# Background layer-norm of the second token half: first 512 columns split into fp16 hi/lo pairs during chunk 0 and loaded straight into the X operand rows

A Trainium2 kernel in raw Bass for eight cores, reviewed for correctness before it was run.

## The reference

~~~python
import numpy as np
import jax
import jax.numpy as jnp
def _softmax(x, axis=-1):
    return jax.nn.softmax(x, axis=axis)
def _gelu(x):
    return jax.nn.gelu(x, approximate=True)
def _silu(x):
    return jax.nn.silu(x)
def _sigmoid(x):
    return jax.nn.sigmoid(x)
def _layernorm(x, axis=-1, eps=1e-5):
    m = jnp.mean(x, axis=axis, keepdims=True)
    v = jnp.var(x, axis=axis, keepdims=True)
    return (x - m) / jnp.sqrt(v + eps)
def _scatter_add(tgt, idx, src, axis=0):
    return tgt.at[idx].add(src)
def _segment_sum(src, seg, n):
    return jax.ops.segment_sum(src, seg, n)
kernel_name = 'mk_prb_d1_jaxref_2048_7d9f79'
def setup_inputs(seed: int = 0):
    np.random.seed(seed)
    _w = jnp.asarray
    def _L0_attn_setup():
        import jax, jax.numpy as jnp
        import numpy as np
        C = 8.0
        B, S, D = (4, 4096, 2048)
        key = jax.random.key(seed)
        k1, k2, k3, k4 = jax.random.split(key, 4)
        x = jax.random.normal(k1, (B, S, D), dtype=jnp.float32)
        std = 1.0 / np.sqrt(D)
        Wa = jax.random.normal(k2, (D, D), dtype=jnp.float32) * std
        Wx = jax.random.normal(k3, (D, D), dtype=jnp.float32) * std
        ba = jnp.zeros((D,), dtype=jnp.float32)
        bx = jnp.zeros((D,), dtype=jnp.float32)
        u = jax.random.uniform(k4, (D,), minval=0.9, maxval=0.999, dtype=jnp.float32)
        Lam = -jnp.log(u ** (-1.0 / C) - 1.0)
        return {'x': x, 'Wa': Wa, 'Wx': Wx, 'ba': ba, 'bx': bx, 'Lam': Lam}
    _L0_attn_in = _L0_attn_setup()
    def _L0_ffn_setup():
        import jax, jax.numpy as jnp
        import numpy as np
        RANK = 64
        SCALING = 1.0 / RANK
        TEMPERATURE = 1.0
        key = jax.random.key(seed)
        k_x, k_a, k_b, k_w = jax.random.split(key, 4)
        B_, S, D = (4, 2048, 2048)
        E, R, O = (8, RANK, 2048)
        x = jax.random.normal(k_x, (B_, S, D), dtype=jnp.float32)
        A = jax.random.normal(k_a, (E, R, D), dtype=jnp.float32) * (1.0 / np.sqrt(D))
        Bw = jax.random.normal(k_b, (E, O, R), dtype=jnp.float32) * 0.02
        Wr = jax.random.normal(k_w, (E, D), dtype=jnp.float32) * (1.0 / np.sqrt(D))
        br = jnp.zeros((E,), dtype=jnp.float32)
        return {'x': x, 'A': A, 'B': Bw, 'Wr': Wr, 'br': br}
    _L0_ffn_in = _L0_ffn_setup()
    _d = {
        "L0_attn_x": _L0_attn_in["x"],
        "L0_attn_Wa": _L0_attn_in["Wa"],
        "L0_attn_Wx": _L0_attn_in["Wx"],
        "L0_attn_ba": _L0_attn_in["ba"],
        "L0_attn_bx": _L0_attn_in["bx"],
        "L0_attn_Lam": _L0_attn_in["Lam"],
        "L0_ffn_A": _L0_ffn_in["A"],
        "L0_ffn_B": _L0_ffn_in["B"],
        "L0_ffn_Wr": _L0_ffn_in["Wr"],
        "L0_ffn_br": _L0_ffn_in["br"],
    }
    _x0 = _d["L0_attn_x"]
    _d["L0_attn_x"] = jax.random.normal(jax.random.fold_in(jax.random.key(seed), 1), (8, 2048, 2048), dtype=_x0.dtype)
    del _x0
    return _d
def reference(L0_attn_x, L0_attn_Wa, L0_attn_Wx, L0_attn_ba, L0_attn_bx, L0_attn_Lam, L0_ffn_A, L0_ffn_B, L0_ffn_Wr, L0_ffn_br):
    def _L0_attn_ref(x, Wa, Wx, ba, bx, Lam):
        import jax, jax.numpy as jnp
        import numpy as np
        C = 8.0
        B, S, D = (4, 4096, 2048)
        r = jax.nn.sigmoid(jnp.einsum('bsd,hd->bsh', x, Wa) + ba)
        i = jax.nn.sigmoid(jnp.einsum('bsd,hd->bsh', x, Wx) + bx)
        log_a = -C * jax.nn.softplus(-Lam) * r
        a = jnp.exp(log_a)
        u = jnp.sqrt(1.0 - a ** 2) * (i * x)
        a_t = jnp.moveaxis(a, 1, 0)
        u_t = jnp.moveaxis(u, 1, 0)
        def step(h, au):
            at, ut = au
            h = at * h + ut
            return (h, h)
        h0 = jnp.zeros((x.shape[0], x.shape[2]), dtype=x.dtype)
        _, y = jax.lax.scan(step, h0, (a_t, u_t))
        return jnp.moveaxis(y, 0, 1)
    def _L0_ffn_ref(x, A, B, Wr, br):
        import jax, jax.numpy as jnp
        import numpy as np
        RANK = 64
        SCALING = 1.0 / RANK
        TEMPERATURE = 1.0
        batch, seq, d = x.shape
        E, out_dim = (B.shape[0], B.shape[1])
        x_flat = x.reshape(-1, d)
        logits = (x_flat @ Wr.T + br) / TEMPERATURE
        probs = jax.nn.softmax(logits, axis=-1)
        expert_idx = jnp.argmax(probs, axis=-1)
        expert_weight = jnp.max(probs, axis=-1)
        h = jnp.einsum('nd,erd->ner', x_flat, A)
        y = jnp.einsum('ner,eor->neo', h, B) * SCALING
        sel = jnp.take_along_axis(y, expert_idx[:, None, None], axis=1)[:, 0, :]
        out_flat = sel * expert_weight[:, None]
        return out_flat.reshape(batch, seq, out_dim)
    x = L0_attn_x
    xn = _layernorm(x, axis=-1)
    x = x + _L0_attn_ref(xn, L0_attn_Wa, L0_attn_Wx, L0_attn_ba, L0_attn_bx, L0_attn_Lam) + _L0_ffn_ref(xn, L0_ffn_A, L0_ffn_B, L0_ffn_Wr, L0_ffn_br)
    return x
~~~

## The kernel before

This version passed the check below.

Parts that the change does not touch are left out, as marked.

~~~python
import numpy as np
from contextlib import ExitStack
import concourse.bass as bass
import concourse.mybir as mybir
from concourse.bass_utils import run_bass_kernel_spmd
F32 = mybir.dt.float32
BF16 = mybir.dt.bfloat16
F16 = mybir.dt.float16
AF = mybir.ActivationFunctionType
ALU = mybir.AluOpType
AX = mybir.AxisListType.X
S = 2048
D = 2048
ER = 512
EPS = 1e-5
XS = 128.0
NC = 2
NR = 5
LA = 4
XCOMBO = {"P1": 0, "P6": 1, "P7": 2, "P4": 3, "P2": 4, "P5": 5, "P3": 6}
class Sem:
    def __init__(self, h):
# ... lines 23 to 27 left out
class Queue:
    def __init__(self, sem):
        self.sem = sem
        self.items = []
        self.met = {}
    def need(self, toks):
        for t in toks:
            if t is None:
                continue
            if isinstance(t, list):
                self.need(t)
                continue
            sem, v = t
            if self.met.get(id(sem), 0) < v:
                self.met[id(sem)] = v
                self.items.append(("wait", sem.h, v))
    def op(self, name, *args, after=(), inc=True, **kw):
        self.need(after)
        if inc:
            tok = self.sem.bump(1)
# ... lines 48 to 50 left out
        return None
    def dma(self, out, in_, sem, after=()):
        self.need(after)
        tok = sem.bump(16)
        self.items.append(("dma", out, in_, sem.h))
        return tok
    def run(self, e):
# ... lines 58 to 70 left out
        for it in self.items:
            if it[0] == "wait":
                e.wait_ge(it[1], it[2])
            elif it[0] == "dma":
                e.dma_start(it[1], it[2]).then_inc(it[3], 16)
            else:
                i = calls[it[1]]()(*it[2], **it[3])
                if it[4] is not None:
                    i.then_inc(it[4], it[5])
def build_nc():
    nc = bass.Bass("TRN2", target_bir_lowering=False)
    def din(name, shape, dt=F32):
        return nc.dram_tensor(name, shape, dt, kind="ExternalInput").ap()
    xin = din("x", [S, D])
    xT = din("xT", [D, S])
    wu = din("wu", [16, 4, 128, 1024])
    apk = din("apk", [D, ER])
    btu = din("btu", [16, 128, 512])
    wr_d = din("wr", [128, 128])
    ba_d = din("ba_t", [128, 16])
    bx_d = din("bx_t", [128, 16])
    lam_d = din("lam_t", [128, 16])
    brb_d = din("brb", [128, 32])
    id_d = din("ident", [128, 128])
    on_d = din("ones", [128, 128])
    sel_d = din("selr", [128, 8])
    out = nc.dram_tensor("out", [D, S], F32, kind="ExternalOutput").ap()
    ad = nc.dram_tensor("ad", [16, 128, 1024], BF16, kind="Internal").ap()
    xnd = nc.dram_tensor("xnd", [D, 1024], F32, kind="Internal").ap()
    hgd = nc.dram_tensor("hgd", [2, 4, 128, 2048], BF16, kind="Internal").ap()
    top = ExitStack()
    def newsem(name):
        return Sem(top.enter_context(nc.semaphore(name)))
    def sb(name, shape, dt=F32):
        return top.enter_context(nc.sbuf_tensor(name, shape, dt))
    ident = sb("identf", [128, 128])
    ones = sb("onesf", [128, 128])
    selr = sb("selrf", [128, 8])
    brb = sb("brbf", [128, 32])
    ba = sb("ba_s", [128, 16])
    bx = sb("bx_s", [128, 16])
    lam = sb("lam_s", [128, 16])
    cng = sb("cng", [128, 16])
    epsb = sb("epsb", [128, 1])
    wrhl = sb("wrhl", [128, 512], BF16)
    car = sb("car", [128, 16])
    st6 = sb("st6", [128, 24])
    mv = [sb(f"mv{c}", [128, 16]) for c in range(NC)]
    sd = sb("sd", [128, 8])
    rs = sb("rs", [128, 8])
    rsx = sb("rsx", [128, 8])
    nbx = sb("nbx", [128, 8])
    g_lt = sb("g_lt", [128, 64])
# ... lines 124 to 133 left out
    g_tm = sb("g_tm", [128, 8])
    xh = [sb(f"xh{j}", [128, 4096], F16) for j in range(7)]
    xl = [sb(f"xl{j}", [128, 4096], F16) for j in range(7)]
    ring = [sb(f"ring{j}", [128, 2048], BF16) for j in range(NR)]
    btb = sb("btb", [128, 2048], BF16)
    wf = [sb(f"wf{j}", [128, 1024]) for j in range(6)]
    ch = [sb(f"ch{j}", [128, 512]) for j in range(19)]
    aux = [sb(f"aux{j}", [128, 512]) for j in range(2)]
    bank = [top.enter_context(nc.psum_tensor(f"pb{j}", [128, 512], F32))
            for j in range(8)]
    PE = Queue(newsem("q_pe"))
    ACT = Queue(newsem("q_act"))
    DVE = Queue(newsem("q_dve"))
    POOL = Queue(newsem("q_pool"))
    SP = Queue(newsem("q_sp"))
    def xc(j, kt, lo=False):
        t = xl[j] if lo else xh[j]
        return t[:, kt * 512:kt * 512 + 512]
    def ks(kt):
        return slice(kt * 128, kt * 128 + 128)
    def tcols(c, tb):
        return slice(c * 1024 + tb * 512, c * 1024 + tb * 512 + 512)
    def half(t, j):
        return t[:, j * 512:j * 512 + 512]
    s_cst = newsem("s_cst")
    s_id = newsem("s_id")
    s_wf = [newsem(f"s_wf{j}") for j in range(6)]
    s_wh = [newsem(f"s_wh{j}") for j in range(12)]
    s_ch = [newsem(f"s_ch{j}") for j in range(18)]
    s_ar = [newsem(f"s_ar{j}") for j in range(16)]
    s_ad = [newsem(f"s_ad{j}") for j in range(16)]
    s_nd = [newsem(f"s_nd{j}") for j in range(2)]
    s_out = [newsem(f"s_out{j}") for j in range(4)]
    s_end = [newsem(f"s_end{j}") for j in range(4)]
    s_rg = [newsem(f"s_rg{j}") for j in range(NR)]
    s_aux = [newsem(f"s_aux{j}") for j in range(2)]
    s_stg = [newsem(f"s_stg{j}") for j in range(4)]
    x_ok = [[None] * 8 for _ in range(7)]
    x_free = [None] * 7
    row_free = [[None] * 8 for _ in range(7)]
    hg_ok = {}
    wf_free = [[] for _ in range(6)]
    ring_free = [[] for _ in range(NR)]
    ch_free = [[] for _ in range(19)]
    aux_free = [[], []]
    bank_free = [[] for _ in range(8)]
    btb_free = []
    id_ok = SP.dma(ident[:], id_d, s_id)
    eps_ok = DVE.op("memset", epsb[:], EPS)
    z = DVE.op("memset", wrhl[:], 0.0)
    sq0 = ACT.op("activation", sd[:, 0:1], epsb[:], AF.Sqrt, after=[eps_ok])
    for t, d in ((ones, on_d), (selr, sel_d), (brb, brb_d),
                 (ba, ba_d), (bx, bx_d), (lam, lam_d)):
        cst = ACT.dma(t[:], d, s_cst)
    wrf = ch[17]
    wr_ld = ACT.dma(wrf[:, 0:128], wr_d, s_ch[17])
    def wr_view(o):
        return bass.AP(wrhl, o, [[512, 128], [32, 16], [1, 8]])
    late = {}
    def router_weights():
        src = bass.AP(wrf, 0, [[512, 128], [8, 16], [1, 8]])
        t = ACT.op("activation", wr_view(0), src, AF.Copy, after=[wr_ld, z])
        p = DVE.op("tensor_tensor", wr_view(8), src, wr_view(0), ALU.subtract,
                   after=[wr_ld, t])
        ch_free[17] = [p]
        late["wr"] = [t, p]
    def decay_rates():
        t = ACT.op("activation", cng[:], lam[:], AF.Exp, scale=-1.0, after=[cst])
        t = ACT.op("activation", lam[:], cng[:], AF.Ln, bias=1.0, after=[t])
        late["cng"] = ACT.op("activation", cng[:], lam[:], AF.Copy, scale=-8.0,
                             after=[t])
    st_hist = {}
    def stat_sum(c, i, j, buf, ld):
        w = [ld]
        if j == 0:
            w.append(st_hist.get("aggr"))
# ... lines 210 to 215 left out
    BCM, BCR = ch[7], ch[18]
    def bcast_diag(c, tb, free):
# ... lines 218 to 221 left out
        for i in range(4):
            k = 8 * tb + 2 * i
            DVE.op("tensor_scalar", BCM[:, ks(i)], ident[:], mv[c][:, k:k + 1],
                   None, ALU.mult, after=w)
            r = DVE.op("tensor_scalar", BCR[:, ks(i)], ident[:], rs[:, i:i + 1],
                       XS, ALU.mult, ALU.mult, after=[r])
        st_hist["dg"] = r
        return r
    def bcast(dg):
        for b, d in ((4, BCM), (5, BCR)):
            for i in range(4):
                p = PE.op("matmul", bank[b][:, ks(i)], ones[:], d[:, ks(i)],
                          start=True, stop=True, skip_group_check=True,
                          after=[cst, dg, bank_free[b]], inc=(i == 3))
        m = DVE.op("copy", BCM[:], bank[4][:], after=[p])
        r = ACT.op("activation", BCR[:], bank[5][:], AF.Copy, after=[p])
        bank_free[4], bank_free[5] = [m], [r]
        return [m, r]
    wh = [half(wf[j // 2], j % 2) for j in range(12)]
    XB = wh[:8]
    xb_free = {j: [] for j in range(8)}
    xb_idle = list(range(8))
    def xb_next():
        b = xb_idle.pop(0)
        return b, XB[b]
    def xb_give(b, toks):
        xb_free[b] = list(toks)
        xb_idle.append(b)
    def cast(src, ready, j, kt):
        return ACT.op("activation", xc(j, kt), src, AF.Copy,
                      after=[ready, x_free[j], row_free[j][kt]])
    def residue(src, t, j, kt):
        p = DVE.op("tensor_tensor", xc(j, kt, True), src, xc(j, kt),
                   ALU.subtract, after=[t, x_free[j], row_free[j][kt]])
        x_ok[j][kt] = [t, p]
        return [t, p]
    TMP = (3, 4, 5, 6, 7, 8, 9, 10)
    tmp_ok = [None] * 8
    chx = [t[:].bitcast(F16) for t in ch]
    def tmp_view(kt, lo):
        return half(chx[TMP[kt]], 1 if lo else 0)
    owed = []
    def pay():
        while owed:
            owed.pop(0)()
    def combos(kt, B12, n1, B22, n2):
        w = [n1, ch_free[TMP[kt]]]
        c12 = ACT.op("activation", tmp_view(kt, False), B12, AF.Copy, after=w)
        c22 = cast(B22, n2, 6, kt)
        b3, T1 = xb_next()
        q = DVE.op("tensor_tensor", T1, B12, xc(0, kt), ALU.subtract,
                   after=[n1, xb_free[b3], x_ok[0][kt]])
        q = DVE.op("tensor_tensor", T1, T1, xc(0, kt, True), ALU.subtract, after=[q])
        pay()
        cT1 = cast(T1, q, 5, kt)
        d12 = DVE.op("tensor_tensor", tmp_view(kt, True), B12,
                     tmp_view(kt, False), ALU.subtract, after=w + [c12])
        tmp_ok[kt] = [c12, d12]
        s22 = residue(B22, c22, 6, kt)
        b4, T3 = xb_next()
        q3 = DVE.op("tensor_tensor", T3, B22, B12, ALU.subtract,
                    after=[n1, n2, xb_free[b4]])
        cT3 = cast(T3, q3, 2, kt)
        b5, T2 = xb_next()
        q2 = DVE.op("tensor_tensor", T2, B22, T1, ALU.subtract,
                    after=[n2, q, xb_free[b5]])
        cT2 = cast(T2, q2, 1, kt)
        xb_give(b3, residue(T1, cT1, 5, kt) + [q2])
        xb_give(b4, residue(T3, cT3, 2, kt))
        b6, X3 = xb_next()
        q4 = DVE.op("tensor_tensor", X3, xc(4, kt), T2, ALU.subtract,
                    after=[q2, xb_free[b6], x_ok[4][kt]])
        q5 = DVE.op("tensor_tensor", X3, X3, xc(4, kt, True), ALU.add, after=[q4])
        cX3 = cast(X3, q5, 3, kt)
        xb_give(b5, residue(T2, cT2, 1, kt) + [q4])
        owed.append(lambda: xb_give(b6, residue(X3, cX3, 3, kt)))
        return [c12, d12, q3], s22 + [q2, q3]
    XN = {0: (2, 5), 1: (1, 3)}
    LF = (0, 1, 2, 3, 4, 5, None, None, None, None, 0, 1, 2, 3, 0, 1)
# ... lines 301 to 314 left out
    def land_load(p):
        f = LF[p]
        row = (p // 2) * 128
        land[p] = SP.dma(land_at(p), xin[row:row + 128,
                                         (p % 2) * 1024:(p % 2) * 1024 + 1024],
                         s_wh[p - 6] if f is None else s_wf[f],
                         after=[land_free[f]] if f is not None else [])
    def tile_sums(i):
        for j in range(4):
            p = 2 * i + j // 2
            stat_sum(0, i, j, half(land_at(p), j % 2), land[p])
        late["sd", i] = ACT.op("activation", sd[:, i:i + 1],
                               mv[0][:, 2 * i + 1:2 * i + 2], AF.Sqrt,
                               bias=epsb[:], after=[st_hist[(0, i)], sq0])
    def norm_tile(i):
# ... lines 330 to 335 left out
        for h in range(2):
# ... lines 337 to 341 left out
            if LF[p] is None:
                for kt in range(8):
                    row_free[6][kt] = [row_free[6][kt], t]
            else:
                land_free[LF[p]] = [t]
            xn_ok[i // 4, i % 4, h] = t
    def transposed(tb, kt, b):
        for i in range(4):
            p = PE.op("matmul", bank[b][:, ks(i)],
                      xn_tile(tb, i, kt // 8)[:, kt % 8, :], ident[:],
                      start=True, stop=True, skip_group_check=True,
                      after=[id_ok, xn_ok[tb, i, kt // 8], bank_free[b]], inc=(i == 3))
        row_free[XN[tb][kt // 8]][kt % 8] = p
        return p
    first_cast = {}
    def x_first0(n):
        kt = KORD[n]
        b = n % 3
        p = transposed(0, kt, b)
        first_cast[n] = cast(bank[b][:], p, 0 if kt < 8 else 4, kt % 8)
    def x_first0_lo(n):
        kt = KORD[n]
        bank_free[n % 3] = residue(bank[n % 3][:], first_cast[n],
                                   0 if kt < 8 else 4, kt % 8)
    def x_second0(kt):
        p1 = transposed(1, kt, 0)
        p2 = transposed(1, kt + 8, 2)
        b, B12 = xb_next()
        t = ACT.op("activation", B12, bank[0][:], AF.Copy, after=[p1, xb_free[b]])
        bank_free[0] = [t]
        f1, f2 = combos(kt, B12, t, bank[2][:], p2)
        xb_give(b, f1)
        bank_free[2] = f2
    nd_ok = {}
    x1_ld, x2_ld = {}, {}
    def xn_load(tb, kt):
        b, v = xb_next()
        ld = SP.dma(v, xnd[ks(kt), tb * 512:tb * 512 + 512], s_wh[b],
                    after=[xb_free[b], nd_ok[tb, kt]])
        return b, v, ld
    def x_first1(n):
        kt = KORD[n]
        b, v, ld = x1_ld[n]
        first_cast[n] = cast(v, ld, 0 if kt < 8 else 4, kt % 8)
    def x_first1_lo(n):
        kt = KORD[n]
        b, v, ld = x1_ld[n]
        xb_give(b, residue(v, first_cast[n], 0 if kt < 8 else 4, kt % 8))
    def x_second1_load(kt):
        x2_ld[kt] = (xn_load(1, kt), xn_load(1, kt + 8))
    def x_second1(kt):
        (b1, B12, l1), (b2, B22, l2) = x2_ld[kt]
        f1, f2 = combos(kt, B12, l1, B22, l2)
        xb_give(b1, f1)
        xb_give(b2, f2)
    KORD = [k for i in range(8) for k in (i, i + 8)]
    HB = (4, 5, 6, 7)
    RB = 3
    AST = (0, 1, 2)
    rg = [half(r[:].bitcast(F32), j) for r in ring for j in range(2)]
    btf = btb[:].bitcast(F32)
    AR = [x.bitcast(BF16) for x in
          rg[0:4] + wh[8:12] + [half(btf, 0), half(btf, 1)] + rg[4:10]]
    a_ld, a_ok, a_done, ad_ok = {}, {}, {}, {}
    ar_free = [[] for _ in range(16)]
    def a_load(n):
        f = AST[n % 3]
        kt = KORD[n]
        a_ld[n] = SP.dma(ch[f][:], apk[ks(kt), :], s_ch[f], after=[ch_free[f]])
    def a_row(n):
        f = AST[n % 3]
        first_cast["a", n] = ACT.op("activation", half(AR[n], 0), ch[f][:],
                                    AF.Copy, after=[a_ld[n], ar_free[n]])
    def a_row_lo(n):
        f = AST[n % 3]
        t = first_cast["a", n]
        p = DVE.op("tensor_tensor", half(AR[n], 1), ch[f][:], half(AR[n], 0),
                   ALU.subtract, after=[a_ld[n], ar_free[n], t])
        ch_free[f] = [t, p]
        a_ok[n] = [t, p]
        ad_ok[n] = POOL.dma(ad[n], AR[n], s_ad[n], after=[t, p])
    def a_again(n):
        a_ok[n] = [SP.dma(AR[n], ad[n], s_ar[n], after=[ad_ok[n], ar_free[n]])]
    h_mov = []
    h_done = {}
    def h_step(c, tb, n):
        kt = KORD[n]
        if n == 0:
            h_mov.clear()
        hi, lo = half(AR[n], 0), half(AR[n], 1)
        if tb == 0:
            j = 0 if kt < 8 else 4
            mh, ml, xt_ok = xc(j, kt % 8), xc(j, kt % 8, True), x_ok[j][kt % 8]
        elif kt < 8:
            mh, ml, xt_ok = tmp_view(kt, False), tmp_view(kt, True), tmp_ok[kt]
        else:
            mh, ml, xt_ok = xc(6, kt - 8), xc(6, kt - 8, True), x_ok[6][kt - 8]
        h_mov.append((kt, mh, ml))
        for e in range(4):
            for i, (w, m) in enumerate(((hi, mh), (hi, ml), (lo, mh))):
                p = PE.op("matmul", bank[HB[e]][:], w[:, ks(e)], m,
                          start=(n == 0 and i == 0), stop=(n == 15 and i == 2),
                          skip_group_check=True,
                          after=[a_ok[n], xt_ok,
                                 bank_free[HB[e]] if n == 0 else None],
                          inc=(i == 2 and (e == 3 or n == 15)))
                if n == 15 and i == 2:
                    h_done[e] = p
        a_done[n] = p
        ar_free[n] = [p] + ([ad_ok[n]] if c == 0 else [])
        if n % 4 == 3:
            for i in range(2):
                for g in range(4):
                    k, m0, m1 = h_mov[n - 3 + g]
                    r = PE.op("matmul", bank[RB][32 * g:32 * g + 32, :],
                              wrhl[:, k * 32:k * 32 + 32], m1 if i else m0,
                              start=(n == 3 and i == 0),
                              stop=(n == 15 and i == 1),
                              skip_group_check=True, tile_position=(0, 32 * g),
                              after=[late["wr"],
                                     bank_free[RB] if n == 3 else None],
                              inc=(i == 1 and g == 3))
            h_done[4] = r
    def h_out(blocks, lgb):
        ok = []
        for e in range(4):
            b = blocks[e]
            w = [h_done[e], ch_free[b]]
            if e % 2 == 0:
                t = ACT.op("activation", ch[b][:], bank[HB[e]][:], AF.Copy, after=w)
            else:
                t = DVE.op("copy", ch[b][:], bank[HB[e]][:], after=w)
            bank_free[HB[e]] = [t]
            ok.append(t)
        lg = ACT.op("activation", ch[lgb][:], bank[RB][:], AF.Copy,
                    after=[h_done[4], ch_free[lgb]])
        bank_free[RB] = [lg]
# ... lines 479 to 485 left out
    def logits_t(lgs):
        for j in range(8):
            lg, b = lgs[j // 4]
            p = PE.op("matmul", bank[4][:, j * 8:j * 8 + 8], ch[b][:, ks(j % 4)],
                      selr[:], start=True, stop=True, skip_group_check=True,
                      after=[lg, cst, bank_free[4]], inc=(j == 7))
        return p
    def gates(p):
# ... lines 494 to 498 left out
        m = DVE.op("reduce_max", g_mx[:], g8(g_lt), axis=AX, after=[t])
        t = DVE.op("tensor_tensor", g8(g_ls), g8(g_lt), g8b(g_mx), ALU.subtract,
                   after=[m])
        x = ACT.op("activation", g_ex[:], g_ls[:], AF.Exp, after=[t])
# ... lines 503 to 522 left out
    GXB = (18, 10)
    GSB = (None, None, 14, 17)
# ... lines 525 to 530 left out
    def gate_rows(tb, t, b):
        gx = ch[GXB[tb]][:]
        for j in range(4):
            p = PE.op("matmul", bank[b][:, ks(j)], gx[:, ks(j)], ident[:],
                      start=True, stop=True, skip_group_check=True,
                      after=[t, id_ok, bank_free[b]], inc=(j == 3))
        gx_free[tb] = p
        return p
    def gated(c, tb, e, blk, h_ok, p, b):
# ... lines 540 to 544 left out
        bank_free[b] = [t]
        sg = (aux[i] if i < 2 else ch[blk_s])[:].bitcast(BF16)
        free = aux_free[i] if i < 2 else ch_free[blk_s]
        hi, lo = half(sg, 0), half(sg, 1)
        h = ACT.op("activation", hi, hf, AF.Copy, after=[t, free])
        def end():
            q = DVE.op("tensor_tensor", lo, hf, hi, ALU.subtract, after=[t, h])
            o = hgd[c, e].rearrange("p (w t n) -> p w t n", w=2, t=2)[:, :, tb, :]
            s = POOL.dma(o, sg.rearrange("p (w n) -> p w n", w=2), s_stg[i],
                       after=[h, q])
            if i < 2:
                aux_free[i] = [s]
            else:
                ch_free[blk_s] = [s]
# ... lines 559 to 561 left out
    UNITS = 16
    ITEMS = [(0, "P1"), (0, "P2")]
    for u in range(UNITS):
        y = u % 2 == 1
        ITEMS.append((u, "P6"))
        ITEMS += [(u, "H0")] if y else []
        ITEMS.append((u, "P5"))
# ... lines 569 to 577 left out
    NP = len(ITEMS)
    B_, C_ = 2, 3
    S1B, S2B = 0, 1
    AB, IB, SB, XSB, RTB = (2, 3, 4, 5), (6, 6, 13, 8), (9, 10, 11, 12), 13, (14, 15, 16, 17)
    YBK = (4, 5, 6, 7)
    slot_n = [0]
    car_ok = {}
    def gate_phase(c, background):
# ... lines 586 to 626 left out
        SRC = {"P1": ("A11", "A11"), "P2": ("A12", "A12"), "P6": ("S2", "S2"),
# ... lines 628 to 676 left out
        def product(q):
# ... lines 678 to 703 left out
            A_ = u % 2
# ... lines 705 to 797 left out
        def stores():
            for hp, blk, o in outs:
                ht = hp + 8 * (blk // 2)
                r = RTB[blk]
                Q, s = (SP, s_end[blk]) if hp == 7 else (POOL, s_out[blk])
                ch_free[r] = [Q.dma(out[ks(ht), tcols(c, blk % 2)], ch[r][:],
                                    s, after=[o])]
            outs.clear()
        def bt_load(hp, o):
            bt_ld[o] = SP.dma(ch[XSB][:], btu[hp + 8 * o], s_ch[XSB],
                              after=[ch_free[XSB]])
        bt_ld = {}
        def bt_split(hp, o):
            hi = btb[:, o * 1024:o * 1024 + 512]
            lo = btb[:, o * 1024 + 512:o * 1024 + 1024]
            w = [bt_ld[o], btb_free]
            h = ACT.op("activation", hi, ch[XSB][:], AF.Copy, after=w)
            p = DVE.op("tensor_tensor", lo, ch[XSB][:], hi, ALU.subtract,
                       after=w + [h])
            ch_free[XSB] = [h, p]
            bt_ok[hp] = bt_ok.get(hp, []) + [h, p]
        def after_product(q):
# ... lines 820 to 822 left out
            if name == "P1":
                copy_out(u, "P1", S1B)
            elif name == "P6":
                copy_out(u, "P6", S2B)
            elif name == "P7":
                copy_out(u, "P7", S1B)
            if not isx:
                if name == "P2":
                    t = add_out(u, "P2", S1B, AB[0])
                    a_t[0] = sig(AB[0], ch[AB[0]][:], ba, h1, t)
                    if hp > 0:
                        scan(hp - 1, 2)
                        finish(hp - 1, 0)
                        finish(hp - 1, 1)
                elif name == "P6":
                    if hp > 0:
                        scan(hp - 1, 3)
                        finish(hp - 1, 2)
                        bt_load(hp, 0)
                elif name == "P5":
                    if hp > 0:
                        finish(hp - 1, 3)
# ... lines 845 to 866 left out
            if name == "P2":
# ... lines 868 to 873 left out
                i_t[0] = i_add
            elif name == "P6":
                for blk in range(4):
                    r = RTB[blk]
                    r_t[blk] = SP.dma(ch[r][:], xT[ks(hp + 8 * (blk // 2)),
                                                   tcols(c, blk % 2)],
                                      s_ch[r], after=[ch_free[r]])
# ... lines 881 to 883 left out
            elif name == "H0":
                scaled_x(hp, 0)
            elif name == "P5":
                i_t[0] = sig(IB[0], ch[IB[0]][:], bx, h1, i_t[0])
                scan(hp, 0)
            elif name == "P7":
                t = add_out(u, "P7", S1B, IB[3])
                i_t[3] = sig(IB[3], ch[IB[3]][:], bx, h2, t)
            elif name == "H2":
                scaled_x(hp, 1)
            elif name == "H3":
# ... lines 895 to 939 left out
    HT = ((11, 12, 15, 16), (6, 7, 8, 9))
    LT = (14, 17)
    def x_and_h(c, gp):
        begin, prep, product, after_product, load, combine, step = gp
        for n in range(16):
            if c == 0:
                if 1 <= n < 5:
                    norm_tile(3 + n)
                if n == 2:
                    land_load(14)
                    land_load(15)
                if n < 4:
                    tile_sums(4 + n)
                if n + 3 < 16:
                    x_first0(n + 3)
                    a_row(n + 3)
                if n + 2 < 16:
                    x_first0_lo(n + 2)
                    a_row_lo(n + 2)
                if n + 5 < 16:
                    a_load(n + 5)
                if n == 2:
                    router_weights()
                if n == 4:
                    for j in range(8):
                        xb_free[j] = list(land_free[j // 2])
                    decay_rates()
                if n in (7, 10, 13):
                    x_second0((n - 7) // 3)
            else:
                if n + 11 < 16:
                    x1_ld[n + 11] = xn_load(0, KORD[n + 11])
                if n + 7 < 16:
                    x_first1(n + 7)
                if n + 6 < 16:
                    x_first1_lo(n + 6)
                    a_again(n + 6)
                if n in (6, 9, 12):
                    x_second1_load((n - 6) // 3)
                if n in (8, 11, 14):
                    x_second1((n - 8) // 3)
            h_step(c, 0, n)
        lgs, hoks = [], []
        lg, hok = h_out(HT[0], LT[0])
        lgs.append((lg, LT[0]))
        hoks.append(hok)
        if c == 1:
            x_second1_load(3)
        for n in range(16):
            kt = n // 2
            if n % 2 == 0 and kt + 3 < 8:
                if c == 0:
                    x_second0(kt + 3)
                else:
                    x_second1(kt + 3)
                    if kt + 4 < 8:
                        x_second1_load(kt + 4)
            if n == 10:
                pay()
                for w in range(4):
                    wf_free[w] = xb_free[2 * w] + xb_free[2 * w + 1]
                load(0, "A21", None)
                load(0, "A22", None)
            h_step(c, 1, n)
            if n == 8:
                wf_free[4] = ar_free[4] + ar_free[5]
                wf_free[5] = ar_free[6] + ar_free[7]
                begin()
            if n in (11, 13):
                s = (n - 11) // 2
                ring_free[s] = ar_free[2 * s] + ar_free[2 * s + 1]
                prep(s)
            if n == 13:
                combine(2)
        for s in (2, 3, 4):
            ring_free[s] = ar_free[6 + 2 * s] + ar_free[7 + 2 * s]
        btb_free[:] = ar_free[8] + ar_free[9]
        hd = [h_done[e] for e in range(5)]
        for b in TMP:
            ch_free[b] = ch_free[b] + hd
        lg, hok = h_out(HT[1], LT[1])
        lgs.append((lg, LT[1]))
# ... lines 1022 to 1049 left out
                    f()
            if q == 6:
                for i in range(2):
                    ch_free[GXB[i]] = [gx_free[i]]
        return run
    todo = [("st", n) for n in range(32)]
    norms = {tb: [(tb, kt) for kt in KORD] for tb in range(2)}
    loaded = []
    aux_at = [0, 0]
    bc = {"tb": 0, "stage": 0, "tok": None, "last": []}
    def later_tokens(t, wa):
        while loaded and loaded[0][2] <= t - 2:
            task, b, _, ld = loaded.pop(0)
            if task[0] == "st":
                n = task[1]
                aux_free[b] = [stat_sum(1, n // 4, n % 4, aux[b][:], ld)]
                aux_at[b] = t
            else:
                _, tb, kt = task
                v = aux[b][:]
                q = DVE.op("tensor_tensor", v, v, BCM[:], ALU.subtract,
                           after=[ld, bc["tok"]])
                q = DVE.op("tensor_tensor", v, v, BCR[:], ALU.mult, after=[q])
                bc["last"] = [q]
                nd_ok[tb, kt] = POOL.dma(xnd[ks(kt), tb * 512:tb * 512 + 512], v,
                                         s_nd[b], after=[q])
                aux_free[b] = [nd_ok[tb, kt]]
                aux_at[b] = t + 2
        tb = bc["tb"]
        if bc["stage"] == 1:
            if wa and t >= bc["at"] + 2:
                bc["tok"] = bcast(bc["dg"])
                bc["stage"] = 2
        elif bc["stage"] == 0 and tb < 2 and (1, 4 * tb + 3) in st_hist:
            bc["dg"] = bcast_diag(1, tb, bc["last"] + ch_free[7] + ch_free[18])
            bc["stage"], bc["at"] = 1, t
        elif bc["stage"] == 2 and not norms[tb] and \
                not any(x[0][0] == "nm" for x in loaded):
            bc["tb"], bc["stage"] = tb + 1, 0
        for b in range(2):
            if aux_at[b] > t or any(x[1] == b for x in loaded):
                continue
            tb = bc["tb"]
            if bc["stage"] == 2 and norms[tb]:
                _, kt = norms[tb].pop(0)
                ld = SP.dma(aux[b][:], xT[ks(kt), tcols(1, tb)], s_aux[b],
                            after=[aux_free[b]])
                loaded.append((("nm", tb, kt), b, t, ld))
            elif todo:
                task = todo.pop(0)
                n = task[1]
                row = 1024 + (n // 4) * 128
                ld = SP.dma(aux[b][:], xin[row:row + 128,
                                           (n % 4) * 512:(n % 4) * 512 + 512],
                            s_aux[b], after=[aux_free[b]])
                loaded.append((task, b, t, ld))
    tails = {}
    bgt = [0]
    def bg0(q):
        tails[0](q)
        u, name = ITEMS[q]
        if q >= 8 and not (bc["tb"] == 2):
            later_tokens(bgt[0], u % 2 == 0 and name in ("P2", "P6", "P5", "P7"))
            bgt[0] += 1
        if u == UNITS - 1:
            if name == "P7":
                for j in range(8):
                    xb_free[j] = list(wf_free[j // 2])
                for n in range(8):
                    x1_ld[n] = xn_load(0, KORD[n])
            if name == "H2":
                x_first1(0)
                x_first1(1)
            if name == "H3":
                for s in (0, 1):
                    ar_free[2 * s] = ar_free[2 * s + 1] = list(ring_free[s])
                for n in (4, 5, 6, 7):
                    ar_free[n] = list(wf_free[4 + (n - 4) // 2])
                ar_free[8] = ar_free[9] = list(btb_free)
                for n in range(4):
                    a_again(n)
                x_first1_lo(0)
                x_first1(2)
                x_first1(3)
            if name == "P4":
                for n in (1, 2, 3):
                    x_first1_lo(n)
                x_first1(4)
                x_first1(5)
                for n in (8, 9, 10):
                    x1_ld[n] = xn_load(0, KORD[n])
                for n in (4, 5):
                    a_again(n)
            if name == "P3":
                x_first1_lo(4)
                x_first1_lo(5)
                x_first1(6)
                for s in (2, 3, 4):
                    ar_free[6 + 2 * s] = ar_free[7 + 2 * s] = list(ring_free[s])
    def bg1(q):
        tails[1](q)
    def go_on(gp):
        begin, prep, product, after_product, load, combine, step = gp
        for q in range(2, LA):
            combine(q + 1)
            prep(q)
        for q in range(NP):
            step(q)
    for p in range(8):
        land_load(p)
    for n in range(3):
        a_load(n)
    for p in (8, 9):
        land_load(p)
    for i in range(4):
        tile_sums(i)
        if i == 3:
            a_row(0)
        norm_tile(i)
        if i < 2:
            land_load(10 + 2 * i)
            land_load(11 + 2 * i)
    x_first0(0)
    x_first0(1)
    a_row(1)
    a_row_lo(0)
    x_first0_lo(0)
    x_first0_lo(1)
    a_row_lo(1)
    a_load(3)
    a_load(4)
    x_first0(2)
    a_row(2)
    gp0 = gate_phase(0, bg0)
    hl = x_and_h(0, gp0)
    tails[0] = all_gates(0, *hl)
    go_on(gp0)
    xb_idle.sort()
    gp1 = gate_phase(1, bg1)
    hl = x_and_h(1, gp1)
    tails[1] = all_gates(1, *hl)
    go_on(gp1)
    for b in range(4):
        SP.need([(s_end[b], s_end[b].n)])
        POOL.need([(s_out[b], s_out[b].n)])
    for i in range(4):
        POOL.need([(s_stg[i], s_stg[i].n)])
    for i in range(16):
        POOL.need([(s_ad[i], s_ad[i].n)])
    for i in range(2):
        POOL.need([(s_nd[i], s_nd[i].n)])
    with nc.Block("all") as blk:
        @blk.sync
        def _(sync):
            SP.run(sync)
        @blk.tensor
        def _(tensor):
            PE.run(tensor)
        @blk.scalar
        def _(scalar):
            ACT.run(scalar)
        @blk.vector
        def _(vector):
            DVE.run(vector)
        @blk.gpsimd
        def _(gpsimd):
            POOL.run(gpsimd)
    top.close()
    return nc
def _prep_shared(inputs):
    f32 = np.float32
    Wa = np.asarray(inputs["L0_attn_Wa"], f32)
    Wx = np.asarray(inputs["L0_attn_Wx"], f32)
    A = np.asarray(inputs["L0_ffn_A"], f32)
    B = np.asarray(inputs["L0_ffn_B"], f32)
    Wr = np.asarray(inputs["L0_ffn_Wr"], f32)
# ... lines 1226 to 1238 left out
    return {
# ... lines 1240 to 1247 left out
        "brb": np.ascontiguousarray(np.tile(br.reshape(1, 8), (128, 4))),
# ... lines 1249 to 1264 left out
~~~

## The change

While chunk 0's products run, the background task already normalises chunk 1's tokens. For the first 512 of them it now also makes the fp16 hi/lo split there, staging the pair in `aux[1]` and storing it to a new DRAM tensor `xpd`. Near the end of chunk 0, `pair_load` brings the pairs directly into `xh`/`xl` rows of operands 0 and 4, which removes the casts and residues of `x_first1` from the switch between chunks. The freed `XB` buffers let the second-half combinations start earlier in chunk 1.

~~~diff
--- before.py
+++ after.py
@@ -95,9 +95,10 @@
     on_d = din("ones", [128, 128])
     sel_d = din("selr", [128, 8])
     out = nc.dram_tensor("out", [D, S], F32, kind="ExternalOutput").ap()
     ad = nc.dram_tensor("ad", [16, 128, 1024], BF16, kind="Internal").ap()
-    xnd = nc.dram_tensor("xnd", [D, 1024], F32, kind="Internal").ap()
+    xnd = nc.dram_tensor("xnd", [D, 512], F32, kind="Internal").ap()
+    xpd = nc.dram_tensor("xpd", [16, 2, 128, 512], F16, kind="Internal").ap()
     hgd = nc.dram_tensor("hgd", [2, 4, 128, 2048], BF16, kind="Internal").ap()
     top = ExitStack()
     def newsem(name):
         return Sem(top.enter_context(nc.semaphore(name)))
@@ -162,8 +163,10 @@
     s_ch = [newsem(f"s_ch{j}") for j in range(18)]
     s_ar = [newsem(f"s_ar{j}") for j in range(16)]
     s_ad = [newsem(f"s_ad{j}") for j in range(16)]
     s_nd = [newsem(f"s_nd{j}") for j in range(2)]
+    s_pd = newsem("s_pd")
+    s_xp = [newsem(f"s_xp{j}") for j in range(16)]
     s_out = [newsem(f"s_out{j}") for j in range(4)]
     s_end = [newsem(f"s_end{j}") for j in range(4)]
     s_rg = [newsem(f"s_rg{j}") for j in range(NR)]
     s_aux = [newsem(f"s_aux{j}") for j in range(2)]
@@ -372,29 +375,28 @@
         f1, f2 = combos(kt, B12, t, bank[2][:], p2)
         xb_give(b, f1)
         bank_free[2] = f2
     nd_ok = {}
-    x1_ld, x2_ld = {}, {}
-    def xn_load(tb, kt):
+    x2_ld = {}
+    def pair_load(n):
+        kt = KORD[n]
+        j, r = 0 if kt < 8 else 4, kt % 8
+        w = [x_free[j], row_free[j][r], nd_ok[0, kt]]
+        SP.dma(xc(j, r), xpd[kt, 0], s_xp[n], after=w)
+        x_ok[j][r] = SP.dma(xc(j, r, True), xpd[kt, 1], s_xp[n])
+    def xn_load(kt):
         b, v = xb_next()
-        ld = SP.dma(v, xnd[ks(kt), tb * 512:tb * 512 + 512], s_wh[b],
-                    after=[xb_free[b], nd_ok[tb, kt]])
+        ld = SP.dma(v, xnd[ks(kt), :], s_wh[b], after=[xb_free[b], nd_ok[1, kt]])
         return b, v, ld
-    def x_first1(n):
-        kt = KORD[n]
-        b, v, ld = x1_ld[n]
-        first_cast[n] = cast(v, ld, 0 if kt < 8 else 4, kt % 8)
-    def x_first1_lo(n):
-        kt = KORD[n]
-        b, v, ld = x1_ld[n]
-        xb_give(b, residue(v, first_cast[n], 0 if kt < 8 else 4, kt % 8))
     def x_second1_load(kt):
-        x2_ld[kt] = (xn_load(1, kt), xn_load(1, kt + 8))
+        x2_ld[kt] = (xn_load(kt), xn_load(kt + 8))
     def x_second1(kt):
         (b1, B12, l1), (b2, B22, l2) = x2_ld[kt]
         f1, f2 = combos(kt, B12, l1, B22, l2)
         xb_give(b1, f1)
         xb_give(b2, f2)
+        if kt + 2 < 8:
+            x_second1_load(kt + 2)
     KORD = [k for i in range(8) for k in (i, i + 8)]
     HB = (4, 5, 6, 7)
     RB = 3
     AST = (0, 1, 2)
@@ -966,36 +968,24 @@
                     decay_rates()
                 if n in (7, 10, 13):
                     x_second0((n - 7) // 3)
             else:
-                if n + 11 < 16:
-                    x1_ld[n + 11] = xn_load(0, KORD[n + 11])
-                if n + 7 < 16:
-                    x_first1(n + 7)
                 if n + 6 < 16:
-                    x_first1_lo(n + 6)
                     a_again(n + 6)
-                if n in (6, 9, 12):
-                    x_second1_load((n - 6) // 3)
-                if n in (8, 11, 14):
-                    x_second1((n - 8) // 3)
+                if n % 3 == 1 and n < 15:
+                    x_second1(n // 3)
             h_step(c, 0, n)
         lgs, hoks = [], []
         lg, hok = h_out(HT[0], LT[0])
         lgs.append((lg, LT[0]))
         hoks.append(hok)
-        if c == 1:
-            x_second1_load(3)
         for n in range(16):
             kt = n // 2
-            if n % 2 == 0 and kt + 3 < 8:
-                if c == 0:
-                    x_second0(kt + 3)
-                else:
-                    x_second1(kt + 3)
-                    if kt + 4 < 8:
-                        x_second1_load(kt + 4)
-            if n == 10:
+            if n % 2 == 0 and c == 0 and kt + 3 < 8:
+                x_second0(kt + 3)
+            if n % 2 == 0 and c == 1 and kt + 5 < 8:
+                x_second1(kt + 5)
+            if n == (10, 7)[c]:
                 pay()
                 for w in range(4):
                     wf_free[w] = xb_free[2 * w] + xb_free[2 * w + 1]
                 load(0, "A21", None)
@@ -1070,12 +1060,26 @@
                 q = DVE.op("tensor_tensor", v, v, BCM[:], ALU.subtract,
                            after=[ld, bc["tok"]])
                 q = DVE.op("tensor_tensor", v, v, BCR[:], ALU.mult, after=[q])
                 bc["last"] = [q]
-                nd_ok[tb, kt] = POOL.dma(xnd[ks(kt), tb * 512:tb * 512 + 512], v,
-                                         s_nd[b], after=[q])
-                aux_free[b] = [nd_ok[tb, kt]]
-                aux_at[b] = t + 2
+                if tb == 0:
+                    pr = aux[1][:].bitcast(F16)
+                    hi, lo = half(pr, 0), half(pr, 1)
+                    h = ACT.op("activation", hi, v, AF.Copy,
+                               after=[q, aux_free[1]])
+                    q = DVE.op("tensor_tensor", lo, v, hi, ALU.subtract,
+                               after=[h])
+                    nd_ok[0, kt] = POOL.dma(
+                        xpd[kt].rearrange("w p c -> p w c"),
+                        pr.rearrange("p (w c) -> p w c", w=2), s_pd,
+                        after=[h, q])
+                    aux_free[0], aux_free[1] = [h, q], [nd_ok[0, kt]]
+                    aux_at[0] = aux_at[1] = t
+                else:
+                    nd_ok[1, kt] = POOL.dma(xnd[ks(kt), :], v, s_nd[b],
+                                            after=[q])
+                    aux_free[b] = [nd_ok[1, kt]]
+                    aux_at[b] = t + 2
         tb = bc["tb"]
         if bc["stage"] == 1:
             if wa and t >= bc["at"] + 2:
                 bc["tok"] = bcast(bc["dg"])
@@ -1090,8 +1094,10 @@
             if aux_at[b] > t or any(x[1] == b for x in loaded):
                 continue
             tb = bc["tb"]
             if bc["stage"] == 2 and norms[tb]:
+                if tb == 0 and b == 1:
+                    continue
                 _, kt = norms[tb].pop(0)
                 ld = SP.dma(aux[b][:], xT[ks(kt), tcols(1, tb)], s_aux[b],
                             after=[aux_free[b]])
                 loaded.append((("nm", tb, kt), b, t, ld))
@@ -1111,40 +1117,34 @@
         if q >= 8 and not (bc["tb"] == 2):
             later_tokens(bgt[0], u % 2 == 0 and name in ("P2", "P6", "P5", "P7"))
             bgt[0] += 1
         if u == UNITS - 1:
+            if name == "P6":
+                for n in range(7):
+                    pair_load(n)
+            if name == "P5":
+                for n in range(7, 14):
+                    pair_load(n)
             if name == "P7":
+                xb_idle.sort()
                 for j in range(8):
                     xb_free[j] = list(wf_free[j // 2])
-                for n in range(8):
-                    x1_ld[n] = xn_load(0, KORD[n])
-            if name == "H2":
-                x_first1(0)
-                x_first1(1)
+                x_second1_load(0)
+                x_second1_load(1)
             if name == "H3":
+                for n in (14, 15):
+                    pair_load(n)
                 for s in (0, 1):
                     ar_free[2 * s] = ar_free[2 * s + 1] = list(ring_free[s])
                 for n in (4, 5, 6, 7):
                     ar_free[n] = list(wf_free[4 + (n - 4) // 2])
                 ar_free[8] = ar_free[9] = list(btb_free)
                 for n in range(4):
                     a_again(n)
-                x_first1_lo(0)
-                x_first1(2)
-                x_first1(3)
             if name == "P4":
-                for n in (1, 2, 3):
-                    x_first1_lo(n)
-                x_first1(4)
-                x_first1(5)
-                for n in (8, 9, 10):
-                    x1_ld[n] = xn_load(0, KORD[n])
                 for n in (4, 5):
                     a_again(n)
             if name == "P3":
-                x_first1_lo(4)
-                x_first1_lo(5)
-                x_first1(6)
                 for s in (2, 3, 4):
                     ar_free[6 + 2 * s] = ar_free[7 + 2 * s] = list(ring_free[s])
     def bg1(q):
         tails[1](q)
@@ -1183,9 +1183,8 @@
     gp0 = gate_phase(0, bg0)
     hl = x_and_h(0, gp0)
     tails[0] = all_gates(0, *hl)
     go_on(gp0)
-    xb_idle.sort()
     gp1 = gate_phase(1, bg1)
     hl = x_and_h(1, gp1)
     tails[1] = all_gates(1, *hl)
     go_on(gp1)
@@ -1197,8 +1196,9 @@
     for i in range(16):
         POOL.need([(s_ad[i], s_ad[i].n)])
     for i in range(2):
         POOL.need([(s_nd[i], s_nd[i].n)])
+    POOL.need([(s_pd, s_pd.n)])
     with nc.Block("all") as blk:
         @blk.sync
         def _(sync):
             SP.run(sync)
~~~

## The check

The check is the build for the chip, then a run in the instruction-level simulator with its race detector on. The run must end, and the outputs must be finite and agree with the reference within bounds. The ways it can end:

A. it passes
B. a data race: two accesses to the same memory (SBUF, PSUM or DRAM) that nothing orders, a PSUM bank conflict among them
C. a semaphore race: a wait that different increments can meet, or an increment or clear that is not ordered with a wait and can change what the wait sees
D. deadlock or hang: instructions wait on each other for ever, whether the build finds the cycle, the simulator stops, or the run times out
E. NaN or inf turns up in an output or on the way
F. wrong values: finite, but they differ from the reference by more than the check allows
G. a read of memory that was never written or still holds another tile's data, or an access out of bounds
H. the build refuses the kernel: no space, an operand or instruction that the hardware rules do not allow, or a check of the builder such as low-precision accumulation
I. the chip stops the program with an error

## The review, before the run

**Least trusted place: `aux[1]` at the end of the tb 0 normalisation.** For tb 0, `aux[0]` holds the fp32 tile and `aux[1]` is the fp16 staging buffer. The only thing that keeps other loads out of `aux[1]` is `if tb == 0 and b == 1: continue`. That line sits inside `if bc["stage"] == 2 and norms[tb]:`, so it protects `aux[1]` only while `norms[0]` is non-empty. A tile is popped when its load is issued and processed two calls later.

Counting calls (`t = q - 8`):
- Statistics: two loads per even t. Tasks 14 and 15 are processed at t=16, so `bcast_diag` runs there with `at=16`.
- `bcast` needs `wa` (even unit; P2, P6, P5 or P7) and t >= 18, i.e. q >= 26. With 7 items per even unit and 11 per odd one (taking H0..H3), unit 2's group ends at q=26, past its P7. The next chance is (4,"P2"), just before (4,"P6") at q=38, so t is at most about 29.
- Stage 2 is therefore set before the t=30 loads. At least tasks 30 and 31 are still in `todo`. An earlier broadcast would leave more.
- Normalisation then loads `aux[0]` every two calls: t0, t0+2, ..., t0+30.

At t0+30, b=0 pops the sixteenth tile and `norms[0]` becomes empty. In the same loop b=1 has `aux_at[1] == t` and nothing loaded. It falls to `elif todo:` and issues `SP.dma(aux[b][:], xin[...], s_aux[b], after=[aux_free[b]])`, ordered only after the fifteenth pair store.

At t0+32 the sixteenth tile is processed first. `h = ACT.op("activation", hi, v, AF.Copy, after=[q, aux_free[1]])` writes `aux[1]`, and `aux_free[1]` is still that fifteenth store. ACT waits on `s_aux[0]` through `q`, never on `s_aux[1]`. The DMA write and the ACT write to the same bytes are unordered. The DVE write of `lo` and the POOL read of `pr` are likewise unordered against the load. The statistic task then reads bytes that the pair may have overwritten. The values could also go wrong, but the race detector should speak first.

**Checked and found safe**
- Start of stage 2: statistics still in `aux[1]` are ahead in `loaded` and are popped before the first norm tile.
- `s_pd`: each split waits for the previous store through `aux_free[1]`, so one store is in flight and waits are exact multiples of 16.
- `s_xp[n]`: two DMAs share it, but consumers wait only for the second token, 32, which needs both.
- `aux[0]` reuse: `aux_free[0] = [h, q]` covers both readers.
- `pair_load` destination: P1 and P2 of unit 15 precede its P6, so `x_free[0]` and `x_free[4]` should hold their final PE tokens. Earlier DVE reads by `combos` are ordered through the PE products that consume their results.
- `nd_ok` keys: tb 0 ends near t=62 and tb 1 near t=100 (q about 108), well before q=135, so no lookup fails.
- `XB` count: two prefetched pairs leave four idle. `combos` drops no lower than one, and the steady state is three. `pay()` at n=7 follows `x_second1(7)` at n=4.
- `x_ok` is now one tuple; `need` accepts tuples and lists.
- Semaphores: about 113 in the visible code, against the 256 on the core, of which some are reserved.
- Shapes: `xpd[kt]` as p,w,c matches `pr`. The split arithmetic equals the old cast and residue.
- Deadlock: ACT now waits on a POOL store, whose own waits are for earlier ACT and DVE work. No cycle found.

Chances: A 7%, B 82%, C 2%, D 3%, E 1%, F 3%, G 1%, H 1%, I 0%.

Forecast: B

## The result

The version failed with a data race.

~~~text
RaceCondition: Single-core race (core 0)
WRITE(aux1) without proper synchronization with prior op WRITE(aux1) that updates s_aux1 to 256, but this WRITE only waited on s_aux1 >= 240. The prior op is SDMA packets on HWDGE queue of SP (qSPDynamicHW) engines 0,1,2,3,4,5,6,7,8,9,10,11,12,13,14,15 (#139 on engine 0).
Prior Instruction I-350 :  SP DMACopy out=[dt.float32@aux1_set:[[512, 128], [1, 512]]] in=[dt.float32@x_set+3933184:[[2048, 128], [1, 512]]] queue=qSPDynamicHW mode=Copy oob_is_err=True cce_op=AluOpType.bypass single_packet=False ant_dge_precooked=True  update:S[s_aux1]+=16
Current Instruction I-9512 : ACT Activation out=[dt.float16@aux1_set:[[1024, 128], [1, 512]]] in=[dt.float32@aux0_set:[[512, 128], [1, 512]], 0, 1, 0] func=ActivationFunctionType.Copy  update:S[q_act]++1
~~~

## The repair

A later version passed the same check. Against the failing version:

~~~diff
--- before.py
+++ after.py
@@ -1088,21 +1088,22 @@
             bc["dg"] = bcast_diag(1, tb, bc["last"] + ch_free[7] + ch_free[18])
             bc["stage"], bc["at"] = 1, t
         elif bc["stage"] == 2 and not norms[tb] and \
                 not any(x[0][0] == "nm" for x in loaded):
             bc["tb"], bc["stage"] = tb + 1, 0
         for b in range(2):
             if aux_at[b] > t or any(x[1] == b for x in loaded):
                 continue
             tb = bc["tb"]
+            if b == 1 and ((bc["stage"] == 2 and tb == 0 and norms[0]) or
+                           any(x[0][:2] == ("nm", 0) for x in loaded)):
+                continue
             if bc["stage"] == 2 and norms[tb]:
-                if tb == 0 and b == 1:
-                    continue
                 _, kt = norms[tb].pop(0)
                 ld = SP.dma(aux[b][:], xT[ks(kt), tcols(1, tb)], s_aux[b],
                             after=[aux_free[b]])
                 loaded.append((("nm", tb, kt), b, t, ld))
             elif todo:
                 task = todo.pop(0)
                 n = task[1]
                 row = 1024 + (n // 4) * 128
                 ld = SP.dma(aux[b][:], xin[row:row + 128,
~~~

## Why

**The fault.** In the tb 0 branch of `later_tokens`, `aux[1]` becomes a staging buffer: `pr = aux[1][:].bitcast(F16)` receives `hi` and `lo`, and a POOL store reads them. The code that issues loads is meant to leave `aux[1]` alone for that time, through

`if tb == 0 and b == 1: continue`

This test sits under `if bc["stage"] == 2 and norms[tb]:`. A tile leaves `norms[0]` when its load is issued, but it is split into `aux[1]` two calls later. For the sixteenth tile the protection therefore ends before the tile is used.

**The arithmetic of the message.** The source offset `x_set+3933184` is 1920·2048 + 1024, so row 1920 and column 1024. With `row = 1024 + (n // 4) * 128` and column `(n % 4) * 512`, this is statistics task n = 30. While both buffers alternate, even tasks go to `aux[0]` and odd tasks to `aux[1]`. Tasks 1, 3, ..., 29 make fifteen loads on `s_aux[1]`, that is 240. Task 30 in `aux[1]` is the sixteenth, that is 256. An even task in `aux[1]` shows that the alternation had been broken by the normalisation, with tasks 30 and 31 still in `todo`.

**The order of events.** Let the first tb 0 tile be loaded at call t0.
1. At t0+30 the fifteenth tile is split and stored. `aux_free[1]` becomes that store and `aux_at[1]` becomes t.
2. In the same call, b = 0 pops the sixteenth tile, which empties `norms[0]`.
3. Then b = 1 finds `norms[tb]` empty, falls to `elif todo:` and loads task 30 into `aux[1]`, after the fifteenth store only.
4. At t0+32 the sixteenth tile is first in `loaded`. `h` writes `hi` after `q` and `aux_free[1]`. Neither contains task 30's load, so ACT is known to be past 240 only. This is the reported ACT write.

A second omission follows from the same overlap. When task 30 is popped next, `aux_free[b] = [stat_sum(...)]` replaces the token of the sixteenth pair store, so the next load into `aux[1]` would not wait for POOL's read. The output shows one report and not this one, so this is read from the code.

**The repair.** The working part is the second clause, `any(x[0][:2] == ("nm", 0) for x in loaded)`, tested before either kind of load is chosen. At t0+30 and t0+31 the sixteenth tile is still in `loaded`, so b = 1 is skipped. At t0+32 the tile is popped and split, `aux_free[1]` is its store, and task 31 may load there after that store. Task 30 goes to `aux[0]` after `[h, q]`.

The first clause, together with the deleted inner test, moves the old guard and adds nothing that explains this report. The repair cures the overlap: no load shares `aux[1]` with a pending split. It does not hide the access from the detector, and the later version passed.

**Not settled.** The exact call at which stage 2 began is not printed. Task 30 as the sixteenth load fixes it only to after the loads of tasks 28 and 29 and before those of tasks 30 and 31. Whether the output would have left the bounds is not run.

## On a chip

It can do harm: if task 30's load lands before the split, `hi` and `lo` fill all 2 KiB per partition of `aux[1]` and the later statistics task reads fp16 bits as fp32, and if the load lands late it can overwrite the pair before it is stored. That much rests on the code. The Trainium skill's overview page adds that the engines are independent and that unsynchronised access to the same memory is a real hazard; no chip run is shown.

## The review in hindsight

The forecast was right, and for the right reason. The deciding step was to compare when a tile leaves `norms[0]` (at load) with when it uses `aux[1]` (two calls later): "At t0+30, b=0 pops the sixteenth tile and `norms[0]` becomes empty." The review named the buffer, the load, the ACT write and the missing `s_aux[1]` wait, and the report shows all four. Its estimate that tasks 30 and 31 would remain is confirmed by offset 3933184 and by the values 240 and 256.

One gap is real. The review did not note that `aux_free[b] = [stat_sum(...)]` then discards the sixteenth store's token, which leaves the next load into `aux[1]` unordered with POOL's read.

## What to carry to other kernels

When a buffer of a rotating pair is turned into scratch for another task, keep it reserved until the last task that uses it has been processed, not until the work list is empty: items in flight have already left the list. The next user must still wait for that task's last access to the buffer. Trace the last trip and the change back to the other kind of work, where a guard nested under one branch can let the other branch through. Check also that a single "free" record is not overwritten while two users of the buffer are pending.
